# A change to a kernel

A Trainium2 kernel in Tile for eight cores. Each change is traced through the code before it is run; then its result is given, and at the end why.

## The inputs

From the reference program:

~~~python
kernel_name = 'mk_prb_d1_jaxref_r8_b2efb3'
~~~

The reference program's inputs, by name, type and shape, before any split over the cores:

~~~text
L0_attn_x: bfloat16 [8, 1024, 128]
L0_attn_ln_w: bfloat16 [128]
L0_attn_ln_b: bfloat16 [128]
L0_attn_W_in: bfloat16 [772, 128]
L0_attn_conv_w: bfloat16 [512, 4]
L0_attn_conv_b: bfloat16 [512]
L0_attn_dt_bias: bfloat16 [4]
L0_attn_A_log: bfloat16 [4]
L0_attn_D: bfloat16 [4]
L0_attn_rms_w: bfloat16 [256]
L0_attn_W_out: bfloat16 [128, 256]
L0_ffn_kernel_router_DE: bfloat16 [128, 8]
L0_ffn_kernel_gating_EDF: bfloat16 [8, 128, 256]
L0_ffn_kernel_up_EDF: bfloat16 [8, 128, 256]
L0_ffn_kernel_down_EFD: bfloat16 [8, 256, 128]
~~~

## The kernel

This version passes the check below.

~~~python
import concourse.bass as bass
from concourse import mybir
from concourse.replica_groups import (
    PhysicalAddress,
    get_dma_mask_from_physical,
    logical_to_physical_core_id,
)
F32 = mybir.dt.float32
BF16 = mybir.dt.bfloat16
ACT = mybir.ActivationFunctionType
ALU = mybir.AluOpType
AX = mybir.AxisListType
P = 128
NT = 8
H = 4
EPS = 1e-5
GROUPS = [list(range(8))]
def input_shard_spec():
    return {"L0_attn_x": (("core_a", "core_b", "hbm"), None, None)}
def kernel(tc, ins, outs):
    nc = tc.nc
    pe, dve, act, pool, sp = nc.tensor, nc.vector, nc.scalar, nc.gpsimd, nc.sync
    x_d = ins["L0_attn_x"]
    out_d = outs[0]
    with (
        tc.sbuf_pool(name="const", bufs=1) as cst,
        tc.sbuf_pool(name="work", bufs=3) as wk,
        tc.psum_pool(name="fp", bufs=4) as fpp,
        tc.psum_pool(name="sp", bufs=2) as spp,
        tc.psum_pool(name="acc", bufs=2) as accp,
    ):
        pid = sp.partition_id()
        def psf(shape, dt=F32, name="psf"):
            return fpp.tile(shape, dt, name=name, tag="psf")
        def pss(shape, dt=F32, name="pss"):
            return spp.tile(shape, dt, name=name, tag="pss")
        act.preload_act_table_set("natural_log_exp_and_others")
        x_t = cst.tile([P, NT, P], BF16, name="x_t")
        xv = x_d[0].rearrange("(q p j) d -> p q (j d)", p=P, j=2)
        for hf in range(2):
            sp.dma_start(out=x_t[:, 4 * hf : 4 * hf + 4, :].rearrange("p (q j) d -> p q (j d)", j=2),
                         in_=xv[:, 2 * hf : 2 * hf + 2, :])
        wxbc = cst.tile([P, 4, P], BF16, name="wxbc")
        sp.dma_start(out=wxbc[:], in_=ins["L0_attn_W_in"][256:768, :].rearrange("(c b) d -> c b d", b=4))
        cw = cst.tile([P, 4, 4], BF16, name="cw")
        act.dma_start(out=cw[:], in_=ins["L0_attn_conv_w"].rearrange("(c b) k -> c b k", b=4))
        wzr = cst.tile([P, 2, P], BF16, name="wzr")
        act.dma_start(out=wzr[:], in_=ins["L0_attn_W_in"][0:256, :].rearrange("(c b) d -> c b d", b=2))
        wdt = cst.tile([H, P], BF16, name="wdt")
        act.dma_start(out=wdt[:], in_=ins["L0_attn_W_in"][768:772, :])
        hv = cst.tile([P, 3, H], BF16, name="hv")
        hvk = ("L0_attn_dt_bias", "L0_attn_A_log", "L0_attn_D")
        lnw = cst.tile([P, 2], BF16, name="lnw")
        wr = cst.tile([P, 8], BF16, name="wr")
        sp.dma_start(out=wr[:], in_=ins["L0_ffn_kernel_router_DE"][:, :])
        act.dma_start(out=lnw[:, 0:1], in_=ins["L0_attn_ln_w"][:, None])
        sp.dma_start(out=lnw[:, 1:2], in_=ins["L0_attn_ln_b"][:, None])
        act.dma_start(out=hv[:, 0, :], in_=ins[hvk[0]][None, :].to_broadcast([P, H]))
        sp.dma_start(out=hv[:, 1, :], in_=ins[hvk[1]][None, :].to_broadcast([P, H]))
        wg = cst.tile([P, 8, 256], BF16, name="wg")
        wu = cst.tile([P, 8, 256], BF16, name="wu")
        wd = cst.tile([P, 8, 2, P], BF16, name="wd")
        ones_f = cst.tile([P, P], F32, name="ones_f")
        pool.memset(ones_f[:], 1.0)
        def tri(dt, op, sgn, name):
            t = cst.tile([P, P], dt, name=name)
            pool.affine_select(out=t[:], in_=ones_f[:], compare_op=op, fill=0.0, base=0,
                               pattern=[[sgn, P]], channel_multiplier=-sgn)
            return t
        ident = tri(BF16, ALU.is_equal, 1, "ident")
        sc = []
        for k in range(4):
            s_ = cst.tile([P, 4, P], BF16, name=f"sc{k}")
            pool.tensor_tensor(s_[:], wxbc[:], cw[:, :, k : k + 1].to_broadcast([P, 4, P]), op=ALU.mult)
            sc.append(s_)
        ones_b = cst.tile([P, P], BF16, name="ones_b")
        pool.memset(ones_b[:], 1.0)
        gt_b = tri(BF16, ALU.is_gt, -1, "gt_b")
        le_b = tri(BF16, ALU.is_ge, 1, "le_b")
        le_f = tri(F32, ALU.is_ge, 1, "le_f")
        gt_f = tri(F32, ALU.is_gt, -1, "gt_f")
        pool.dma_start(out=hv[:, 2, :], in_=ins[hvk[2]][None, :].to_broadcast([P, H]))
        cbias = cst.tile([P, 2], BF16, name="cbias")
        pool.dma_start(out=cbias[:], in_=ins["L0_attn_conv_b"][256:512].rearrange("(b c) -> c b", c=P))
        cbrow = cst.tile([1, 256], BF16, name="cbrow")
        pool.dma_start(out=cbrow[:], in_=ins["L0_attn_conv_b"][None, 0:256])
        rw = cst.tile([P, 2], BF16, name="rw")
        pool.dma_start(out=rw[:], in_=ins["L0_attn_rms_w"].rearrange("(b c) -> c b", c=P))
        wo = cst.tile([P, 256], BF16, name="wo")
        pool.dma_start(out=wo[:], in_=ins["L0_attn_W_out"][:, :])
        mhalf = cst.tile([P, 2], F32, name="mhalf")
        pool.memset(mhalf[:], -0.5)
        sp.dma_start(out=wg[:], in_=ins["L0_ffn_kernel_gating_EDF"].rearrange("e d f -> d e f"))
        sp.dma_start(out=wu[:], in_=ins["L0_ffn_kernel_up_EDF"].rearrange("e d f -> d e f"))
        sp.dma_start(out=wd[:], in_=ins["L0_ffn_kernel_down_EFD"].rearrange("e (f b) d -> f e b d", b=2))
        st = cst.tile([P, NT, 6], F32, name="st")
        mv = cst.tile([P, NT, 2], F32, name="mv")
        vv = cst.tile([P, 2, NT], F32, name="vv")
        rs12 = cst.tile([P, 2, NT], F32, name="rs12")
        nb = cst.tile([P, NT], F32, name="nb")
        xn = cst.tile([P, NT, P], BF16, name="xn")
        hs = cst.tile([P, NT, P], BF16, name="hs")
        rs1, rs2 = rs12[:, 0, :], rs12[:, 1, :]
        for hf in range(2):
            s4 = slice(4 * hf, 4 * hf + 4)
            for t in range(4 * hf, 4 * hf + 4):
                dve.bn_stats(out=st[:, t, :], in_=x_t[:, t, :])
            for t in range(4 * hf, 4 * hf + 4):
                dve.bn_aggr(out=mv[:, t, :], in_=st[:, t, :])
            dve.tensor_scalar(vv[:, 0, s4], mv[:, s4, 1], EPS, None, op0=ALU.add)
            dve.tensor_scalar(vv[:, 1, s4], mv[:, s4, 1], 1.0 + EPS, EPS * EPS, op0=ALU.mult, op1=ALU.add)
            act.activation(vv[:, :, s4], vv[:, :, s4], ACT.Ln)
            act.activation(rs12[:, :, s4], vv[:, :, s4], ACT.Exp, scale=-0.5)
        xT = cst.tile([P, NT * P], BF16, name="xT")
        px = psf([P, NT, P], BF16)
        for t in range(NT):
            pe.transpose(px[:, t, :], x_t[:, t, :], ident[:])
        act.copy(xT[:], px[:].rearrange("p a b -> p (a b)"))
        lnwf = cst.tile([P, 2], F32, name="lnwf")
        dve.tensor_copy(lnwf[:], lnw[:])
        hvf = cst.tile([P, 3, H], F32, name="hvf")
        dve.tensor_copy(hvf[:, 0:2], hv[:, 0:2])
        negA = cst.tile([P, H], F32, name="negA")
        act.activation(negA[:], hvf[:, 1, :], ACT.Exp)
        act.preload_act_table_set("softplus")
        hT = cst.tile([P, 3 + NT * P], BF16, name="hT")
        dve.memset(hT[:, 0:3], 0.0)
        xnT = cst.tile([P, NT * P], BF16, name="xnT")
        for hf in range(2):
            s4 = slice(4 * hf, 4 * hf + 4)
            ph = pss([P, 4, P], BF16)
            for t in range(4 * hf, 4 * hf + 4):
                dve.tensor_scalar(hs[:, t, :], x_t[:, t, :], mv[:, t, 0:1], rs2[:, t : t + 1],
                                  op0=ALU.subtract, op1=ALU.mult)
                pe.transpose(ph[:, t - 4 * hf, :], hs[:, t, :], ident[:])
            for q in range(2):
                o = 3 + 512 * hf + 256 * q
                dve.tensor_scalar(hT[:, o : o + 256].rearrange("p (a j) -> p j a", j=2),
                                  ph[:, 2 * q : 2 * q + 2, :], lnwf[:, 0:1], lnwf[:, 1:2],
                                  op0=ALU.mult, op1=ALU.add)
        dve.scalar_tensor_tensor(nb[:], mv[:, :, 0], -1.0, rs1, op0=ALU.mult, op1=ALU.mult)
        wdtT = cst.tile([P, H], BF16, name="wdtT")
        pdt = pss([P, H], BF16)
        pe.transpose(pdt[:, :], wdt[:], ident[0:H, 0:H])
        act.copy(wdtT[:], pdt[:, :])
        wkT = cst.tile([P, 4, 512], BF16, name="wkT")
        for k in range(4):
            pw = psf([P, 4, P], BF16)
            for b in range(4):
                pe.transpose(pw[:, b, :], sc[k][:, b, :], ident[:])
            act.copy(wkT[:, k, :].rearrange("p (c b) -> p b c", b=4), pw[:])
        wz = cst.tile([P, 256], BF16, name="wz")
        pz = pss([P, 2, P], BF16)
        for b in range(2):
            pe.transpose(pz[:, b, :], wzr[:, b, :], ident[:])
        act.copy(wz[:].rearrange("p (c b) -> p b c", b=2), pz[:])
        pd = pss([P, NT, H])
        for t in range(NT):
            pe.matmul(pd[:, t, :], lhsT=hT[:, 3 + t * P : 3 + (t + 1) * P], rhs=wdtT[:], start=True, stop=True)
        dtr = cst.tile([P, NT, H], F32, name="dtr")
        dve.tensor_tensor(dtr[:], pd[:], hvf[:, None, 0, :].to_broadcast([P, NT, H]), op=ALU.add)
        dts = cst.tile([P, NT, H], F32, name="dts")
        act.activation(dts[:], dtr[:], ACT.Softplus)
        act.preload_act_table_set("exp_and_others")
        a = cst.tile([P, NT, H], F32, name="a")
        dve.scalar_tensor_tensor(a[:], dts[:], -1.0, negA[:, None, :].to_broadcast([P, NT, H]),
                                 op0=ALU.mult, op1=ALU.mult)
        a_b = cst.tile([P, NT, H], BF16, name="a_b")
        dve.tensor_copy(a_b[:], a[:])
        af = a[:].rearrange("p c h -> p (c h)")
        pc = pss([P, 3, NT * H])
        pe.matmul(pc[:, 0, :], lhsT=le_f[:], rhs=af, start=True, stop=True)
        pe.matmul(pc[:, 1, :], lhsT=gt_f[:], rhs=af, start=True, stop=True)
        pe.matmul(pc[:, 2, :], lhsT=ones_f[:], rhs=af, start=True, stop=True)
        ea = cst.tile([P, 3, NT, H], F32, name="ea")
        act.activation(ea[:].rearrange("p k c h -> p (k c h)"), pc[:].rearrange("p k f -> p (k f)"), ACT.Exp)
        E_t = cst.tile([P, NT, H, P], BF16, name="E_t")
        for c in range(NT):
            R = wk.tile([P, H, P], BF16, name="R")
            if c % 3 == 2:
                pool.affine_select(out=R[:], in_=a[:, c, :, None].to_broadcast([P, H, P]), compare_op=ALU.is_ge,
                                   fill=0.0, base=0, pattern=[[0, H], [1, P]], channel_multiplier=-1)
            else:
                dve.tensor_tensor(R[:], le_b[:, None, :].to_broadcast([P, H, P]),
                                  a_b[:, c, :, None].to_broadcast([P, H, P]), op=ALU.mult)
            pD = pss([P, H * P])
            pe.matmul(pD[:], lhsT=gt_b[:], rhs=R[:].rearrange("p h l -> p (h l)"), start=True, stop=True)
            act.activation(E_t[:, c, :, :].rearrange("p h l -> p (h l)"), pD[:], ACT.Exp)
        pn = psf([P, NT, P], BF16)
        for t in range(NT):
            act.activation(xn[:, t, :], x_t[:, t, :], ACT.Identity, bias=nb[:, t : t + 1], scale=rs1[:, t : t + 1])
            pe.transpose(pn[:, t, :], xn[:, t, :], ident[:])
        act.copy(xnT[:], pn[:].rearrange("p a b -> p (a b)"))
        pr = psf([P, 9, 8])
        for t in range(NT):
            pe.matmul(pr[:, t, :], lhsT=xT[:, t * P : (t + 1) * P], rhs=wr[:], start=True, stop=True)
        pe.matmul(pr[:, 8, :], lhsT=ones_b[:], rhs=wr[:], start=True, stop=True)
        cs = cst.tile([P, 8], F32, name="cs")
        dve.tensor_copy(cs[:], pr[:, 8, :])
        lg = cst.tile([P, NT, 8], F32, name="lg")
        mcs = cst.tile([P, NT, 8], F32, name="mcs")
        dve.tensor_tensor(mcs[:], mv[:, :, 0:1].to_broadcast([P, NT, 8]),
                          cs[:, None, :].to_broadcast([P, NT, 8]), op=ALU.mult)
        dve.tensor_tensor(lg[:], pr[:, 0:8, :], mcs[:], op=ALU.subtract)
        dve.tensor_tensor(lg[:], lg[:], rs12[:, 0, :, None].to_broadcast([P, NT, 8]), op=ALU.mult)
        red = cst.tile([P, NT], F32, name="red")
        dve.reduce_max(red[:], lg[:], axis=AX.X)
        dve.tensor_tensor(lg[:], lg[:], red[:, :, None].to_broadcast([P, NT, 8]), op=ALU.subtract)
        pb = cst.tile([P, NT, 8], F32, name="pb")
        act.activation(pb[:], lg[:], ACT.Exp)
        sm = cst.tile([P, NT], F32, name="sm")
        dve.reduce_sum(sm[:], pb[:], axis=AX.X)
        dve.reciprocal(sm[:], sm[:])
        dve.tensor_tensor(pb[:], pb[:], sm[:, :, None].to_broadcast([P, NT, 8]), op=ALU.mult)
        m8 = cst.tile([P, NT, 8], F32, name="m8")
        for t in range(NT):
            dve.max(out=m8[:, t, :], in_=pb[:, t, :])
        mm = cst.tile([P, NT, 8], F32, name="mm")
        pool.memset(mm[:], -5.0)
        dve.tensor_copy(mm[:, :, 0:2], m8[:, :, 0:2])
        left = cst.tile([P, NT, 8], F32, name="left")
        for t in range(NT):
            dve.match_replace(out=left[:, t, :], in_to_replace=mm[:, t, :], in_values=pb[:, t, :], imm_value=-1.0)
        ew = cst.tile([P, NT, 8], F32, name="ew")
        dve.tensor_tensor(ew[:], pb[:], m8[:, :, 0:1].to_broadcast([P, NT, 8]), op=ALU.subtract)
        act.activation(ew[:], ew[:], ACT.Exp)
        dve.scalar_tensor_tensor(ew[:], left[:], -1.0, ew[:], op0=ALU.is_equal, op1=ALU.mult)
        dve.reduce_sum(sm[:], ew[:], axis=AX.X)
        dve.reciprocal(sm[:], sm[:])
        w_b = cst.tile([P, 8, NT], BF16, name="w_b")
        dve.tensor_tensor(w_b[:].rearrange("p e t -> p t e"), ew[:],
                          sm[:, :, None].to_broadcast([P, NT, 8]), op=ALU.mult)
        pwt = psf([64, P], BF16)
        pe.transpose(pwt[:], w_b[:].rearrange("p e t -> p (e t)"), ident[:])
        wT = cst.tile([64, P], BF16, name="wT")
        dve.tensor_copy(wT[:], pwt[:])
        w_dram = nc.dram_tensor("w_scratch", [64, P], BF16)
        sp.dma_start(out=w_dram[:, :], in_=wT[:])
        wb = cst.tile([P, 8, NT * P], BF16, name="wb")
        for hf in range(2):
            src = w_dram[:, :].rearrange("(e t) p -> e (t p)", e=8)[:, hf * 512 : (hf + 1) * 512]
            sp.dma_start(out=wb[:, :, hf * 512 : (hf + 1) * 512], in_=src[None, :, :].to_broadcast([P, 8, 512]))
        cbf = cst.tile([P, 2], F32, name="cbf")
        pool.tensor_copy(cbf[:], cbias[:])
        rwf = cst.tile([P, 2], F32, name="rwf")
        pool.tensor_copy(rwf[:], rw[:])
        pool.tensor_copy(hvf[:, 2], hv[:, 2])
        DI = cst.tile([P, H, P], BF16, name="DI")
        pool.tensor_tensor(DI[:], ident[:, None, :].to_broadcast([P, H, P]),
                           hvf[:, 2, :, None].to_broadcast([P, H, P]), op=ALU.mult)
        dd = cst.tile([P, NT, H], F32, name="dd")
        pool.tensor_tensor(dd[:], dts[:], ea[:, 1], op=ALU.mult)
        woT = cst.tile([P, 2, P], BF16, name="woT")
        def prep_wo():
            pwo = pss([P, 2, P], BF16)
            for b in range(2):
                pe.transpose(pwo[:, b, :], wo[:, b * P : (b + 1) * P], ident[:])
            for b in range(2):
                act.mul(woT[:, b, :], pwo[:, b, :], rwf[:, b : b + 1])
        bcT = cst.tile([P, 2, NT * P], BF16, name="bcT")
        X = cst.tile([P, NT, 256], BF16, name="X")
        sz = cst.tile([P, NT, 256], BF16, name="sz")
        Bt = cst.tile([P, NT, P], BF16, name="Bt")
        Gm = cst.tile([P, NT, P], BF16, name="Gm")
        Xdt = cst.tile([P, NT, H, 64], BF16, name="Xdt")
        Xdec = cst.tile([P, NT, H, 64], BF16, name="Xdec")
        def proj_bc(hf, b):
            pb_ = psf([P, 512])
            for k in range(4):
                pe.matmul(pb_[:], lhsT=wkT[:, k, 256 + b * P : 256 + (b + 1) * P],
                          rhs=hT[:, hf * 512 + k : hf * 512 + k + 512], start=(k == 0), stop=(k == 3))
            act.activation(bcT[:, b, hf * 512 : (hf + 1) * 512], pb_[:], ACT.Silu, bias=cbf[:, b : b + 1])
        def proj_x(t2):
            px2 = psf([P, 2, 256])
            for j in range(2):
                t = 2 * t2 + j
                for k in range(4):
                    pe.matmul(px2[:, j, :], lhsT=hT[:, t * P + k : t * P + k + P], rhs=wkT[:, k, 0:256],
                              start=(j == 0 and k == 0), stop=False, skip_group_check=True)
                pe.matmul(px2[:, j, :], lhsT=ones_b[0:1, :], rhs=cbrow[:], start=False, stop=True,
                          skip_group_check=True)
            act.activation(X[:, 2 * t2 : 2 * t2 + 2, :].rearrange("p a b -> p (a b)"),
                           px2[:].rearrange("p a b -> p (a b)"), ACT.Silu)
            for c in (2 * t2, 2 * t2 + 1):
                xc = X[:, c, :].rearrange("p (h q) -> p h q", h=H)
                pool.tensor_tensor(Xdt[:, c], xc, dts[:, c, :, None].to_broadcast([P, H, 64]), op=ALU.mult)
                if c < NT - 1:
                    pool.tensor_tensor(Xdec[:, c], xc, dd[:, c, :, None].to_broadcast([P, H, 64]), op=ALU.mult)
        def proj_z(t2):
            pz2 = psf([P, 2, 256])
            for j in range(2):
                t = 2 * t2 + j
                pe.matmul(pz2[:, j, :], lhsT=hT[:, 3 + t * P : 3 + t * P + P], rhs=wz[:], start=True, stop=True)
            act.activation(sz[:, 2 * t2 : 2 * t2 + 2, :].rearrange("p a b -> p (a b)"),
                           pz2[:].rearrange("p a b -> p (a b)"), ACT.Silu)
        def prep_g(hf):
            s4 = slice(4 * hf, 4 * hf + 4)
            pbt = pss([P, 4, P], BF16)
            for j in range(4):
                c = 4 * hf + j
                pe.transpose(pbt[:, j, :], bcT[:, 0, c * P : (c + 1) * P], ident[:])
            dve.tensor_copy(Bt[:, s4, :], pbt[:])
            pg = pss([P, 4, P])
            for j in range(4):
                c = 4 * hf + j
                pe.matmul(pg[:, j, :], lhsT=bcT[:, 0, c * P : (c + 1) * P], rhs=bcT[:, 1, c * P : (c + 1) * P],
                          start=True, stop=True)
            dve.tensor_tensor(Gm[:, s4, :], pg[:], le_b[:, None, :].to_broadcast([P, 4, P]), op=ALU.mult)
        S = cst.tile([P, H, 64], F32, name="S")
        Sb = cst.tile([P, NT, 256], BF16, name="Sb")
        y = cst.tile([P, NT, 256], BF16, name="y")
        yn = cst.tile([P, NT, 256], BF16, name="yn")
        ss = cst.tile([P, NT], F32, name="ss")
        rsy = cst.tile([P, NT], F32, name="rsy")
        ynT = cst.tile([P, 2, NT * P], BF16, name="ynT")
        def scan(c):
            M = wk.tile([P, H, P], BF16, name="M")
            dve.tensor_tensor(M[:], E_t[:, c], Gm[:, c, None, :].to_broadcast([P, H, P]), op=ALU.mult)
            pY = pss([P, 2, H, 64])
            if c > 0:
                pe.matmul(pY[:, 1].rearrange("p h q -> p (h q)"), lhsT=bcT[:, 1, c * P : (c + 1) * P],
                          rhs=Sb[:, c, :], start=True, stop=True, skip_group_check=True)
                yo = wk.tile([P, H, 64], BF16, name="yo")
                dve.tensor_tensor(yo[:], pY[:, 1], ea[:, 0, c, :, None].to_broadcast([P, H, 64]), op=ALU.mult)
            for h in range(H):
                pe.matmul(pY[:, 0, h, :], lhsT=DI[:, h, :], rhs=X[:, c, h * 64 : (h + 1) * 64],
                          start=(c == 0 and h == 0), stop=False, skip_group_check=True)
            for h in range(H):
                pe.matmul(pY[:, 0, h, :], lhsT=M[:, h, :], rhs=Xdt[:, c, h, :],
                          start=False, stop=(c == 0), skip_group_check=True)
            if c > 0:
                pe.matmul(pY[:, 0].rearrange("p h q -> p (h q)"), lhsT=ident[:],
                          rhs=yo[:].rearrange("p h q -> p (h q)"), start=False, stop=True, skip_group_check=True)
            if c < NT - 1:
                pS = pss([P, H, 64])
                pe.matmul(pS[:].rearrange("p h q -> p (h q)"), lhsT=Bt[:, c, :],
                          rhs=Xdec[:, c].rearrange("p h q -> p (h q)"), start=True, stop=True)
                if c == 0:
                    dve.tensor_copy(S[:], pS[:])
                else:
                    pool.tensor_tensor(S[:], S[:], ea[:, 2, c, :, None].to_broadcast([P, H, 64]), op=ALU.mult)
                    dve.tensor_tensor(S[:], S[:], pS[:], op=ALU.add)
                pool.tensor_copy(Sb[:, c + 1, :], S[:].rearrange("p h q -> p (h q)"))
            dve.tensor_tensor(y[:, c, :], pY[:, 0].rearrange("p h q -> p (h q)"), sz[:, c, :], op=ALU.mult)
            sq = wk.tile([P, 256], BF16, name="sq")
            act.activation(sq[:], y[:, c, :], ACT.Square, accum_out=ss[:, c : c + 1])
        def norm_y(q):
            s2 = slice(2 * q, 2 * q + 2)
            dve.tensor_scalar(rsy[:, s2], ss[:, s2], 1.0 / 256.0, EPS, op0=ALU.mult, op1=ALU.add)
            pool.tensor_tensor(rsy[:, s2], rsy[:, s2], mhalf[:], op=ALU.pow)
            py = pss([P, 2, 2, P], BF16)
            for c in (2 * q, 2 * q + 1):
                act.mul(yn[:, c, :], y[:, c, :], rsy[:, c : c + 1])
                for b in range(2):
                    pe.transpose(py[:, b, c - 2 * q, :], yn[:, c, b * P : (b + 1) * P], ident[:])
            dve.tensor_copy(ynT[:, :, q * 256 : (q + 1) * 256].rearrange("p b (a l) -> p b a l", a=2), py[:])
        accs = {}
        def ffn(q, e):
            sl = slice(q * 256, (q + 1) * 256)
            pool.tensor_tensor(wb[:, e, sl], wb[:, e, sl], xnT[:, sl], op=ALU.mult)
            pg = psf([P, 2, 256])
            pu = psf([P, 2, 256])
            for f in range(2):
                pe.matmul(pg[:, f, :], lhsT=wg[:, e, f::2], rhs=xnT[:, sl], start=True, stop=True)
            for f in range(2):
                pe.matmul(pu[:, f, :], lhsT=wu[:, e, f::2], rhs=wb[:, e, sl], start=True, stop=True)
            sg = wk.tile([P, 2, 256], BF16, name="sg")
            act.activation(sg[:].rearrange("p a b -> p (a b)"), pg[:].rearrange("p a b -> p (a b)"), ACT.Silu)
            hh = wk.tile([P, 2, 256], BF16, name="hh")
            dve.tensor_tensor(hh[:], sg[:], pu[:], op=ALU.mult)
            if e == 0:
                accs[q] = accp.tile([P, 4, P], F32, name="acc")
                for j in range(2):
                    for src in (xT, xnT):
                        pe.matmul(accs[q][:, j, :], lhsT=src[:, q * 256 + j * P : q * 256 + (j + 1) * P],
                                  rhs=ident[:], start=(j == 0 and src is xT), stop=False, skip_group_check=True)
            for f in range(2):
                for j in range(2):
                    pe.matmul(accs[q][:, j, :], lhsT=hh[:, f, j * P : (j + 1) * P], rhs=wd[:, e, f, :],
                              start=False, stop=False, skip_group_check=True)
        finA = cst.tile([P, 3, 256], BF16, name="finA")
        finB = cst.tile([P, 1, 256], BF16, name="finB")
        def finish(q):
            for j in range(2):
                for b in range(2):
                    pe.matmul(accs[q][:, j, :], lhsT=ynT[:, b, q * 256 + j : (q + 1) * 256 : 2], rhs=woT[:, b, :],
                              start=False, stop=(b == 1), skip_group_check=True)
            dst = finA[:, q, :] if q < 3 else finB[:, 0, :]
            act.copy(dst, accs[q][:, 0:2, :].rearrange("p a b -> p (a b)"))
        for hf in range(2):
            for b in range(2):
                proj_bc(hf, b)
            prep_g(hf)
            for t2 in (2 * hf, 2 * hf + 1):
                proj_x(t2)
                proj_z(t2)
        prep_wo()
        units = [(q, e) for q in range(4) for e in range(8)]
        u = 0
        for c in range(NT):
            scan(c)
            for _ in range(2):
                ffn(*units[u])
                u += 1
            if c % 2 == 1:
                norm_y(c // 2)
        finish(0)
        everyA = cst.tile([P, 8, 3, 256], BF16, name="everyA")
        everyB = cst.tile([P, 8, 1, 256], BF16, name="everyB")
        ov = out_d.rearrange("r (q p j) d -> p r q (j d)", p=P, j=2)
        for _ in range(8):
            ffn(*units[u])
            u += 1
        finish(1)
        finish(2)
        for _ in range(2):
            ffn(*units[u])
            u += 1
        with tc.collective(replica_groups=GROUPS, shared_outs=[everyA[:], everyB[:]], sems=2) as cc:
            def send(i, fin, every):
                for arm in tc.SwitchCoreId([mybir.EngineType.Pool], n=128):
                    me = arm.logical % 8
                    base = arm.logical - me
                    def phys(rank):
                        return logical_to_physical_core_id(base + rank, arm.node_id_4, trn_type="TRN2")
                    root = phys(0)
                    masks = {q: get_dma_mask_from_physical(phys(q), root) for q in range(1, 8)}
                    if me == 0:
                        if i == 0:
                            cc.wait_entry_barrier(synchronizes=[everyA[:], everyB[:]])
                        cc.wait_inc(cc.sems[i], sum(m.bit_count() for m in masks.values()), acquire=[every[:]])
                    else:
                        pa = PhysicalAddress.from_phys(root, node_id=arm.node_id_4)
                        cc.remote_dma(every[:, me].rearrange("p a b -> p (a b)"),
                                      fin[:].rearrange("p a b -> p (a b)"),
                                      remote_sem=cc.sems[i], pid=pa.pnc, routing_id=pa.rid,
                                      dma_engine_mask=masks[me])
            send(0, finA, everyA)
            for _ in range(6):
                ffn(*units[u])
                u += 1
            finish(3)
            with tc.If(pid == 0):
                sp.dma_start(out=ov[:, 0, 0:3, :], in_=finA[:])
                for q in range(1, 8):
                    sp.dma_start(out=ov[:, q, 0:3, :], in_=everyA[:, q])
            send(1, finB, everyB)
            with tc.If(pid == 0):
                sp.dma_start(out=ov[:, 0, 3, :], in_=finB[:, 0])
                sp.dma_start(out=ov[:, 1:8, 3, :], in_=everyB[:, 1:8, 0])
~~~

## The check

Each version is built for the chip and then run in the instruction-level simulator with its race detector on. The run must end, and the outputs must be finite and agree with the reference within bounds. A version can fail by a data race, a semaphore race, a deadlock, NaN or inf, wrong values, a read of memory that it has not written, or a refusal by the build. The simulator fills memory that was never written with NaN and refuses most reads of bytes that still belong to an earlier tile. Tile gives a tile its slot at its first write; tiles of one tag take their slots in the order in which the code first writes them, while other ready work may be reordered; a deadlock over slots is found when the kernel is built.

## Change 1, to the kernel above

~~~diff
--- before.py
+++ after.py
@@ -45,18 +45,15 @@
         cw = cst.tile([P, 4, 4], BF16, name="cw")
         act.dma_start(out=cw[:], in_=ins["L0_attn_conv_w"].rearrange("(c b) k -> c b k", b=4))
         wzr = cst.tile([P, 2, P], BF16, name="wzr")
-        act.dma_start(out=wzr[:], in_=ins["L0_attn_W_in"][0:256, :].rearrange("(c b) d -> c b d", b=2))
         wdt = cst.tile([H, P], BF16, name="wdt")
+        wr = cst.tile([P, 8], BF16, name="wr")
+        act.dma_start(out=wr[:], in_=ins["L0_ffn_kernel_router_DE"][:, :])
         act.dma_start(out=wdt[:], in_=ins["L0_attn_W_in"][768:772, :])
+        sp.dma_start(out=wzr[:], in_=ins["L0_attn_W_in"][0:256, :].rearrange("(c b) d -> c b d", b=2))
+        lnw = cst.tile([P, 2], BF16, name="lnw")
+        sp.dma_start(out=lnw[:, 0:1], in_=ins["L0_attn_ln_w"][:, None])
         hv = cst.tile([P, 3, H], BF16, name="hv")
         hvk = ("L0_attn_dt_bias", "L0_attn_A_log", "L0_attn_D")
-        lnw = cst.tile([P, 2], BF16, name="lnw")
-        wr = cst.tile([P, 8], BF16, name="wr")
-        sp.dma_start(out=wr[:], in_=ins["L0_ffn_kernel_router_DE"][:, :])
-        act.dma_start(out=lnw[:, 0:1], in_=ins["L0_attn_ln_w"][:, None])
-        sp.dma_start(out=lnw[:, 1:2], in_=ins["L0_attn_ln_b"][:, None])
-        act.dma_start(out=hv[:, 0, :], in_=ins[hvk[0]][None, :].to_broadcast([P, H]))
-        sp.dma_start(out=hv[:, 1, :], in_=ins[hvk[1]][None, :].to_broadcast([P, H]))
         wg = cst.tile([P, 8, 256], BF16, name="wg")
         wu = cst.tile([P, 8, 256], BF16, name="wu")
         wd = cst.tile([P, 8, 2, P], BF16, name="wd")
@@ -68,28 +65,26 @@
                                pattern=[[sgn, P]], channel_multiplier=-sgn)
             return t
         ident = tri(BF16, ALU.is_equal, 1, "ident")
+        pool.dma_start(out=hv[:, 1, :], in_=ins[hvk[1]][None, :].to_broadcast([P, H]))
+        pool.dma_start(out=lnw[:, 1:2], in_=ins["L0_attn_ln_b"][:, None])
+        pool.dma_start(out=hv[:, 0, :], in_=ins[hvk[0]][None, :].to_broadcast([P, H]))
         sc = []
         for k in range(4):
             s_ = cst.tile([P, 4, P], BF16, name=f"sc{k}")
-            pool.tensor_tensor(s_[:], wxbc[:], cw[:, :, k : k + 1].to_broadcast([P, 4, P]), op=ALU.mult)
             sc.append(s_)
+        cwf = cst.tile([P, 4, 4], F32, name="cwf")
+        for k in range(1, 4):
+            pool.tensor_tensor(sc[k][:], wxbc[:], cw[:, :, k : k + 1].to_broadcast([P, 4, P]), op=ALU.mult)
         ones_b = cst.tile([P, P], BF16, name="ones_b")
         pool.memset(ones_b[:], 1.0)
         gt_b = tri(BF16, ALU.is_gt, -1, "gt_b")
         le_b = tri(BF16, ALU.is_ge, 1, "le_b")
         le_f = tri(F32, ALU.is_ge, 1, "le_f")
         gt_f = tri(F32, ALU.is_gt, -1, "gt_f")
-        pool.dma_start(out=hv[:, 2, :], in_=ins[hvk[2]][None, :].to_broadcast([P, H]))
-        cbias = cst.tile([P, 2], BF16, name="cbias")
-        pool.dma_start(out=cbias[:], in_=ins["L0_attn_conv_b"][256:512].rearrange("(b c) -> c b", c=P))
-        cbrow = cst.tile([1, 256], BF16, name="cbrow")
-        pool.dma_start(out=cbrow[:], in_=ins["L0_attn_conv_b"][None, 0:256])
-        rw = cst.tile([P, 2], BF16, name="rw")
-        pool.dma_start(out=rw[:], in_=ins["L0_attn_rms_w"].rearrange("(b c) -> c b", c=P))
-        wo = cst.tile([P, 256], BF16, name="wo")
-        pool.dma_start(out=wo[:], in_=ins["L0_attn_W_out"][:, :])
         mhalf = cst.tile([P, 2], F32, name="mhalf")
         pool.memset(mhalf[:], -0.5)
+        mm = cst.tile([P, NT, 8], F32, name="mm")
+        pool.memset(mm[:], -5.0)
         sp.dma_start(out=wg[:], in_=ins["L0_ffn_kernel_gating_EDF"].rearrange("e d f -> d e f"))
         sp.dma_start(out=wu[:], in_=ins["L0_ffn_kernel_up_EDF"].rearrange("e d f -> d e f"))
         sp.dma_start(out=wd[:], in_=ins["L0_ffn_kernel_down_EFD"].rearrange("e (f b) d -> f e b d", b=2))
@@ -97,101 +92,75 @@
         mv = cst.tile([P, NT, 2], F32, name="mv")
         vv = cst.tile([P, 2, NT], F32, name="vv")
         rs12 = cst.tile([P, 2, NT], F32, name="rs12")
-        nb = cst.tile([P, NT], F32, name="nb")
         xn = cst.tile([P, NT, P], BF16, name="xn")
         hs = cst.tile([P, NT, P], BF16, name="hs")
         rs1, rs2 = rs12[:, 0, :], rs12[:, 1, :]
+        xT = cst.tile([P, NT * P], BF16, name="xT")
+        lnwf = cst.tile([P, 2], F32, name="lnwf")
+        hvf = cst.tile([P, 3, H], F32, name="hvf")
+        negA = cst.tile([P, H], F32, name="negA")
+        hT = cst.tile([P, 3 + NT * P], BF16, name="hT")
+        xnT = cst.tile([P, NT * P], BF16, name="xnT")
+        wkT = cst.tile([P, 4, 512], BF16, name="wkT")
+        wdtT = cst.tile([P, H], BF16, name="wdtT")
+        wz = cst.tile([P, 256], BF16, name="wz")
+        dve.memset(hT[:, 0:3], 0.0)
+        early = tc.manual_schedule(engines={mybir.EngineType.Activation, mybir.EngineType.DVE})
+        early.__enter__()
         for hf in range(2):
             s4 = slice(4 * hf, 4 * hf + 4)
+            px = psf([P, 4, P], BF16)
             for t in range(4 * hf, 4 * hf + 4):
                 dve.bn_stats(out=st[:, t, :], in_=x_t[:, t, :])
+                pe.transpose(px[:, t - 4 * hf, :], x_t[:, t, :], ident[:])
             for t in range(4 * hf, 4 * hf + 4):
                 dve.bn_aggr(out=mv[:, t, :], in_=st[:, t, :])
             dve.tensor_scalar(vv[:, 0, s4], mv[:, s4, 1], EPS, None, op0=ALU.add)
             dve.tensor_scalar(vv[:, 1, s4], mv[:, s4, 1], 1.0 + EPS, EPS * EPS, op0=ALU.mult, op1=ALU.add)
+            act.copy(xT[:, hf * 512 : (hf + 1) * 512], px[:].rearrange("p a b -> p (a b)"))
             act.activation(vv[:, :, s4], vv[:, :, s4], ACT.Ln)
             act.activation(rs12[:, :, s4], vv[:, :, s4], ACT.Exp, scale=-0.5)
-        xT = cst.tile([P, NT * P], BF16, name="xT")
-        px = psf([P, NT, P], BF16)
-        for t in range(NT):
-            pe.transpose(px[:, t, :], x_t[:, t, :], ident[:])
-        act.copy(xT[:], px[:].rearrange("p a b -> p (a b)"))
-        lnwf = cst.tile([P, 2], F32, name="lnwf")
+        dve.tensor_copy(cwf[:], cw[:])
+        dve.tensor_copy(hvf[:, 0:2], hv[:, 0:2])
         dve.tensor_copy(lnwf[:], lnw[:])
-        hvf = cst.tile([P, 3, H], F32, name="hvf")
-        dve.tensor_copy(hvf[:, 0:2], hv[:, 0:2])
-        negA = cst.tile([P, H], F32, name="negA")
+        for b in range(4):
+            dve.tensor_scalar_mul(sc[0][:, b, :], wxbc[:, b, :], cwf[:, b, 0:1])
         act.activation(negA[:], hvf[:, 1, :], ACT.Exp)
         act.preload_act_table_set("softplus")
-        hT = cst.tile([P, 3 + NT * P], BF16, name="hT")
-        dve.memset(hT[:, 0:3], 0.0)
-        xnT = cst.tile([P, NT * P], BF16, name="xnT")
-        for hf in range(2):
-            s4 = slice(4 * hf, 4 * hf + 4)
+        pdt = pss([P, H], BF16)
+        pe.transpose(pdt[:, :], wdt[:], ident[0:H, 0:H])
+        act.copy(wdtT[:], pdt[:, :])
+        pz = pss([P, 2, P], BF16)
+        for b in range(2):
+            pe.transpose(pz[:, b, :], wzr[:, b, :], ident[:])
+        act.copy(wz[:].rearrange("p (c b) -> p b c", b=2), pz[:])
+        def wk_fold(k):
+            pw = psf([P, 4, P], BF16)
+            for b in range(4):
+                pe.transpose(pw[:, b, :], sc[k][:, b, :], ident[:])
+            act.copy(wkT[:, k, :].rearrange("p (c b) -> p b c", b=4), pw[:])
+        wk_fold(0)
+        for hf in range(2):
             ph = pss([P, 4, P], BF16)
             for t in range(4 * hf, 4 * hf + 4):
                 dve.tensor_scalar(hs[:, t, :], x_t[:, t, :], mv[:, t, 0:1], rs2[:, t : t + 1],
                                   op0=ALU.subtract, op1=ALU.mult)
                 pe.transpose(ph[:, t - 4 * hf, :], hs[:, t, :], ident[:])
-            for q in range(2):
-                o = 3 + 512 * hf + 256 * q
-                dve.tensor_scalar(hT[:, o : o + 256].rearrange("p (a j) -> p j a", j=2),
-                                  ph[:, 2 * q : 2 * q + 2, :], lnwf[:, 0:1], lnwf[:, 1:2],
-                                  op0=ALU.mult, op1=ALU.add)
-        dve.scalar_tensor_tensor(nb[:], mv[:, :, 0], -1.0, rs1, op0=ALU.mult, op1=ALU.mult)
-        wdtT = cst.tile([P, H], BF16, name="wdtT")
-        pdt = pss([P, H], BF16)
-        pe.transpose(pdt[:, :], wdt[:], ident[0:H, 0:H])
-        act.copy(wdtT[:], pdt[:, :])
-        wkT = cst.tile([P, 4, 512], BF16, name="wkT")
-        for k in range(4):
-            pw = psf([P, 4, P], BF16)
-            for b in range(4):
-                pe.transpose(pw[:, b, :], sc[k][:, b, :], ident[:])
-            act.copy(wkT[:, k, :].rearrange("p (c b) -> p b c", b=4), pw[:])
-        wz = cst.tile([P, 256], BF16, name="wz")
-        pz = pss([P, 2, P], BF16)
-        for b in range(2):
-            pe.transpose(pz[:, b, :], wzr[:, b, :], ident[:])
-        act.copy(wz[:].rearrange("p (c b) -> p b c", b=2), pz[:])
+            if hf == 1:
+                for q in range(2):
+                    o = 3 + 256 * q
+                    dve.tensor_scalar(hT[:, o : o + 256].rearrange("p (a j) -> p j a", j=2),
+                                      ph0[:, 2 * q : 2 * q + 2, :], lnwf[:, 0:1], lnwf[:, 1:2],
+                                      op0=ALU.mult, op1=ALU.add)
+            ph0 = ph
+        wk_fold(1)
+        for q in range(2):
+            act.activation(hT[:, 515 + 256 * q : 515 + 256 * (q + 1)].rearrange("p (a j) -> p j a", j=2),
+                           ph0[:, 2 * q : 2 * q + 2, :], ACT.Identity, bias=lnwf[:, 1:2], scale=lnwf[:, 0:1])
         pd = pss([P, NT, H])
         for t in range(NT):
             pe.matmul(pd[:, t, :], lhsT=hT[:, 3 + t * P : 3 + (t + 1) * P], rhs=wdtT[:], start=True, stop=True)
-        dtr = cst.tile([P, NT, H], F32, name="dtr")
-        dve.tensor_tensor(dtr[:], pd[:], hvf[:, None, 0, :].to_broadcast([P, NT, H]), op=ALU.add)
-        dts = cst.tile([P, NT, H], F32, name="dts")
-        act.activation(dts[:], dtr[:], ACT.Softplus)
-        act.preload_act_table_set("exp_and_others")
-        a = cst.tile([P, NT, H], F32, name="a")
-        dve.scalar_tensor_tensor(a[:], dts[:], -1.0, negA[:, None, :].to_broadcast([P, NT, H]),
-                                 op0=ALU.mult, op1=ALU.mult)
-        a_b = cst.tile([P, NT, H], BF16, name="a_b")
-        dve.tensor_copy(a_b[:], a[:])
-        af = a[:].rearrange("p c h -> p (c h)")
-        pc = pss([P, 3, NT * H])
-        pe.matmul(pc[:, 0, :], lhsT=le_f[:], rhs=af, start=True, stop=True)
-        pe.matmul(pc[:, 1, :], lhsT=gt_f[:], rhs=af, start=True, stop=True)
-        pe.matmul(pc[:, 2, :], lhsT=ones_f[:], rhs=af, start=True, stop=True)
-        ea = cst.tile([P, 3, NT, H], F32, name="ea")
-        act.activation(ea[:].rearrange("p k c h -> p (k c h)"), pc[:].rearrange("p k f -> p (k f)"), ACT.Exp)
-        E_t = cst.tile([P, NT, H, P], BF16, name="E_t")
-        for c in range(NT):
-            R = wk.tile([P, H, P], BF16, name="R")
-            if c % 3 == 2:
-                pool.affine_select(out=R[:], in_=a[:, c, :, None].to_broadcast([P, H, P]), compare_op=ALU.is_ge,
-                                   fill=0.0, base=0, pattern=[[0, H], [1, P]], channel_multiplier=-1)
-            else:
-                dve.tensor_tensor(R[:], le_b[:, None, :].to_broadcast([P, H, P]),
-                                  a_b[:, c, :, None].to_broadcast([P, H, P]), op=ALU.mult)
-            pD = pss([P, H * P])
-            pe.matmul(pD[:], lhsT=gt_b[:], rhs=R[:].rearrange("p h l -> p (h l)"), start=True, stop=True)
-            act.activation(E_t[:, c, :, :].rearrange("p h l -> p (h l)"), pD[:], ACT.Exp)
-        pn = psf([P, NT, P], BF16)
-        for t in range(NT):
-            act.activation(xn[:, t, :], x_t[:, t, :], ACT.Identity, bias=nb[:, t : t + 1], scale=rs1[:, t : t + 1])
-            pe.transpose(pn[:, t, :], xn[:, t, :], ident[:])
-        act.copy(xnT[:], pn[:].rearrange("p a b -> p (a b)"))
-        pr = psf([P, 9, 8])
+        pr = pss([P, 9, 8])
         for t in range(NT):
             pe.matmul(pr[:, t, :], lhsT=xT[:, t * P : (t + 1) * P], rhs=wr[:], start=True, stop=True)
         pe.matmul(pr[:, 8, :], lhsT=ones_b[:], rhs=wr[:], start=True, stop=True)
@@ -206,30 +175,66 @@
         red = cst.tile([P, NT], F32, name="red")
         dve.reduce_max(red[:], lg[:], axis=AX.X)
         dve.tensor_tensor(lg[:], lg[:], red[:, :, None].to_broadcast([P, NT, 8]), op=ALU.subtract)
+        dtr = cst.tile([P, NT, H], F32, name="dtr")
+        dve.tensor_tensor(dtr[:], pd[:], hvf[:, None, 0, :].to_broadcast([P, NT, H]), op=ALU.add)
+        dts = cst.tile([P, NT, H], F32, name="dts")
+        act.activation(dts[:], dtr[:], ACT.Softplus)
+        act.preload_act_table_set("exp_and_others")
+        a = cst.tile([P, NT, H], F32, name="a")
+        dve.scalar_tensor_tensor(a[:], dts[:], -1.0, negA[:, None, :].to_broadcast([P, NT, H]),
+                                 op0=ALU.mult, op1=ALU.mult)
+        a_b = cst.tile([P, NT, H], BF16, name="a_b")
+        dve.tensor_copy(a_b[:], a[:])
+        Rs = []
+        for c in range(NT):
+            R = cst.tile([P, H, P], BF16, name=f"R{c}")
+            Rs.append(R)
+        for c in (0, 2, 4, 5, 7):
+            pool.affine_select(out=Rs[c][:], in_=a[:, c, :, None].to_broadcast([P, H, P]), compare_op=ALU.is_ge,
+                               fill=0.0, base=0, pattern=[[0, H], [1, P]], channel_multiplier=-1)
+        for c in (1, 3):
+            dve.tensor_tensor(Rs[c][:], le_b[:, None, :].to_broadcast([P, H, P]),
+                              a_b[:, c, :, None].to_broadcast([P, H, P]), op=ALU.mult)
+        af = a[:].rearrange("p c h -> p (c h)")
+        pc = pss([P, 3, NT * H])
+        pe.matmul(pc[:, 0, :], lhsT=le_f[:], rhs=af, start=True, stop=True)
+        pe.matmul(pc[:, 1, :], lhsT=gt_f[:], rhs=af, start=True, stop=True)
+        pe.matmul(pc[:, 2, :], lhsT=ones_f[:], rhs=af, start=True, stop=True)
+        ea = cst.tile([P, 3, NT, H], F32, name="ea")
+        E_t = cst.tile([P, NT, H, P], BF16, name="E_t")
         pb = cst.tile([P, NT, 8], F32, name="pb")
+        sm = cst.tile([P, NT], F32, name="sm")
+        m8 = cst.tile([P, NT, 8], F32, name="m8")
+        left = cst.tile([P, NT, 8], F32, name="left")
+        ew = cst.tile([P, NT, 8], F32, name="ew")
         act.activation(pb[:], lg[:], ACT.Exp)
-        sm = cst.tile([P, NT], F32, name="sm")
+        act.activation(ea[:].rearrange("p k c h -> p (k c h)"), pc[:].rearrange("p k f -> p (k f)"), ACT.Exp)
         dve.reduce_sum(sm[:], pb[:], axis=AX.X)
         dve.reciprocal(sm[:], sm[:])
         dve.tensor_tensor(pb[:], pb[:], sm[:, :, None].to_broadcast([P, NT, 8]), op=ALU.mult)
-        m8 = cst.tile([P, NT, 8], F32, name="m8")
         for t in range(NT):
             dve.max(out=m8[:, t, :], in_=pb[:, t, :])
-        mm = cst.tile([P, NT, 8], F32, name="mm")
-        pool.memset(mm[:], -5.0)
+        dve.tensor_tensor(ew[:], pb[:], m8[:, :, 0:1].to_broadcast([P, NT, 8]), op=ALU.subtract)
         dve.tensor_copy(mm[:, :, 0:2], m8[:, :, 0:2])
-        left = cst.tile([P, NT, 8], F32, name="left")
         for t in range(NT):
             dve.match_replace(out=left[:, t, :], in_to_replace=mm[:, t, :], in_values=pb[:, t, :], imm_value=-1.0)
-        ew = cst.tile([P, NT, 8], F32, name="ew")
-        dve.tensor_tensor(ew[:], pb[:], m8[:, :, 0:1].to_broadcast([P, NT, 8]), op=ALU.subtract)
-        act.activation(ew[:], ew[:], ACT.Exp)
+        for c in range(NT):
+            pD = (psf if c % 2 else pss)([P, H * P])
+            pe.matmul(pD[:], lhsT=gt_b[:], rhs=Rs[c][:].rearrange("p h l -> p (h l)"), start=True, stop=True)
+            act.activation(E_t[:, c, :, :].rearrange("p h l -> p (h l)"), pD[:], ACT.Exp)
+            if c == 3:
+                act.activation(ew[:], ew[:], ACT.Exp)
+            if c in (4, 5):
+                wk_fold(c - 2)
+        act.preload_act_table_set("silu_and_others")
         dve.scalar_tensor_tensor(ew[:], left[:], -1.0, ew[:], op0=ALU.is_equal, op1=ALU.mult)
         dve.reduce_sum(sm[:], ew[:], axis=AX.X)
         dve.reciprocal(sm[:], sm[:])
         w_b = cst.tile([P, 8, NT], BF16, name="w_b")
         dve.tensor_tensor(w_b[:].rearrange("p e t -> p t e"), ew[:],
                           sm[:, :, None].to_broadcast([P, NT, 8]), op=ALU.mult)
+        dve.tensor_tensor(Rs[6][:], le_b[:, None, :].to_broadcast([P, H, P]),
+                          a_b[:, 6, :, None].to_broadcast([P, H, P]), op=ALU.mult)
         pwt = psf([64, P], BF16)
         pe.transpose(pwt[:], w_b[:].rearrange("p e t -> p (e t)"), ident[:])
         wT = cst.tile([64, P], BF16, name="wT")
@@ -240,6 +245,23 @@
         for hf in range(2):
             src = w_dram[:, :].rearrange("(e t) p -> e (t p)", e=8)[:, hf * 512 : (hf + 1) * 512]
             sp.dma_start(out=wb[:, :, hf * 512 : (hf + 1) * 512], in_=src[None, :, :].to_broadcast([P, 8, 512]))
+        for hf in range(2):
+            pn = psf([P, 4, P], BF16)
+            for t in range(4 * hf, 4 * hf + 4):
+                dve.tensor_scalar(xn[:, t, :], x_t[:, t, :], mv[:, t, 0:1], rs1[:, t : t + 1],
+                                  op0=ALU.subtract, op1=ALU.mult)
+                pe.transpose(pn[:, t - 4 * hf, :], xn[:, t, :], ident[:])
+            dve.tensor_copy(xnT[:, hf * 512 : (hf + 1) * 512], pn[:].rearrange("p a b -> p (a b)"))
+        early.__exit__(None, None, None)
+        cbias = cst.tile([P, 2], BF16, name="cbias")
+        pool.dma_start(out=cbias[:], in_=ins["L0_attn_conv_b"][256:512].rearrange("(b c) -> c b", c=P))
+        cbrow = cst.tile([1, 256], BF16, name="cbrow")
+        pool.dma_start(out=cbrow[:], in_=ins["L0_attn_conv_b"][None, 0:256])
+        pool.dma_start(out=hv[:, 2, :], in_=ins[hvk[2]][None, :].to_broadcast([P, H]))
+        wo = cst.tile([P, 256], BF16, name="wo")
+        pool.dma_start(out=wo[:], in_=ins["L0_attn_W_out"][:, :])
+        rw = cst.tile([P, 2], BF16, name="rw")
+        pool.dma_start(out=rw[:], in_=ins["L0_attn_rms_w"].rearrange("(b c) -> c b", c=P))
         cbf = cst.tile([P, 2], F32, name="cbf")
         pool.tensor_copy(cbf[:], cbias[:])
         rwf = cst.tile([P, 2], F32, name="rwf")
@@ -306,7 +328,6 @@
                 pe.matmul(pg[:, j, :], lhsT=bcT[:, 0, c * P : (c + 1) * P], rhs=bcT[:, 1, c * P : (c + 1) * P],
                           start=True, stop=True)
             dve.tensor_tensor(Gm[:, s4, :], pg[:], le_b[:, None, :].to_broadcast([P, 4, P]), op=ALU.mult)
-        S = cst.tile([P, H, 64], F32, name="S")
         Sb = cst.tile([P, NT, 256], BF16, name="Sb")
         y = cst.tile([P, NT, 256], BF16, name="y")
         yn = cst.tile([P, NT, 256], BF16, name="yn")
@@ -332,15 +353,15 @@
                 pe.matmul(pY[:, 0].rearrange("p h q -> p (h q)"), lhsT=ident[:],
                           rhs=yo[:].rearrange("p h q -> p (h q)"), start=False, stop=True, skip_group_check=True)
             if c < NT - 1:
-                pS = pss([P, H, 64])
-                pe.matmul(pS[:].rearrange("p h q -> p (h q)"), lhsT=Bt[:, c, :],
-                          rhs=Xdec[:, c].rearrange("p h q -> p (h q)"), start=True, stop=True)
-                if c == 0:
-                    dve.tensor_copy(S[:], pS[:])
-                else:
-                    pool.tensor_tensor(S[:], S[:], ea[:, 2, c, :, None].to_broadcast([P, H, 64]), op=ALU.mult)
-                    dve.tensor_tensor(S[:], S[:], pS[:], op=ALU.add)
-                pool.tensor_copy(Sb[:, c + 1, :], S[:].rearrange("p h q -> p (h q)"))
+                pS = pss([P, 256])
+                pe.matmul(pS[:], lhsT=Bt[:, c, :], rhs=Xdec[:, c].rearrange("p h q -> p (h q)"),
+                          start=True, stop=(c == 0))
+                if c > 0:
+                    Sd = wk.tile([P, H, 64], BF16, name="Sd")
+                    pool.tensor_tensor(Sd[:], Sb[:, c, :].rearrange("p (h q) -> p h q", h=H),
+                                       ea[:, 2, c, :, None].to_broadcast([P, H, 64]), op=ALU.mult)
+                    pe.matmul(pS[:], lhsT=ident[:], rhs=Sd[:].rearrange("p h q -> p (h q)"), start=False, stop=True)
+                act.copy(Sb[:, c + 1, :], pS[:])
             dve.tensor_tensor(y[:, c, :], pY[:, 0].rearrange("p h q -> p (h q)"), sz[:, c, :], op=ALU.mult)
             sq = wk.tile([P, 256], BF16, name="sq")
             act.activation(sq[:], y[:, c, :], ACT.Square, accum_out=ss[:, c : c + 1])
@@ -350,14 +371,17 @@
             pool.tensor_tensor(rsy[:, s2], rsy[:, s2], mhalf[:], op=ALU.pow)
             py = pss([P, 2, 2, P], BF16)
             for c in (2 * q, 2 * q + 1):
-                act.mul(yn[:, c, :], y[:, c, :], rsy[:, c : c + 1])
+                dve.tensor_scalar_mul(yn[:, c, :], y[:, c, :], rsy[:, c : c + 1])
                 for b in range(2):
                     pe.transpose(py[:, b, c - 2 * q, :], yn[:, c, b * P : (b + 1) * P], ident[:])
             dve.tensor_copy(ynT[:, :, q * 256 : (q + 1) * 256].rearrange("p b (a l) -> p b a l", a=2), py[:])
         accs = {}
         def ffn(q, e):
             sl = slice(q * 256, (q + 1) * 256)
-            pool.tensor_tensor(wb[:, e, sl], wb[:, e, sl], xnT[:, sl], op=ALU.mult)
+            if q < 2:
+                dve.tensor_tensor(wb[:, e, sl], wb[:, e, sl], xnT[:, sl], op=ALU.mult)
+            else:
+                pool.tensor_tensor(wb[:, e, sl], wb[:, e, sl], xnT[:, sl], op=ALU.mult)
             pg = psf([P, 2, 256])
             pu = psf([P, 2, 256])
             for f in range(2):
~~~

### Trace

1. The hunks in order.
 - Loads: `wr` moves to the act queue, `wzr` and `lnw[:, 0:1]` to sp; `hv[:, 0]`, `hv[:, 1]` and `lnw[:, 1:2]` move to pool, after `ident`.
 - `sc[0]` moves from pool to DVE through the new `cwf`. `mm` and its memset move up. `hv[:, 2]`, `cbias`, `cbrow`, `rw` and `wo` move down.
 - `nb` goes. `early = tc.manual_schedule(...)` now covers Activation and DVE for the prologue.
 - `px` becomes two half tiles (psf). `pdt`, `pz` and `wk_fold` move ahead of the `ph` tiles; the second half of `hT` is written by ACT.
 - `pr` changes tag from psf to pss, and the router maths moves before `dtr`.
 - `R` (work, 3 bufs) becomes `R0`..`R7` in `const`, with new writers; `pD` alternates pss and psf.
 - `xn`/`xnT` moves after the `wb` loads, on DVE.
 - `scan`: `S` goes, the state accumulates in `pS`, and `Sd` is new. `yn` moves to DVE, as does the `wb` product for q < 2.

2. Loads. `cwf` is written by `dve.tensor_copy(cwf[:], cw[:])` before the four `tensor_scalar_mul` calls that read `cwf[:, b, 0:1]`. `lnwf` and `hvf[:, 0:2]` are copied after all their DMAs are traced. `hvf[:, 2]` is still copied on pool after its own, moved, DMA. `cbf`, `rwf` and `woT` come after the moved `cbias`, `rw` and `wo`. `cbrow` is read only in `proj_x`, later still. `sc[0]` is written by DVE before `wk_fold(0)`; `sc[1..3]` by pool before their folds. These close.

3. Does any use of `nb` or `S` survive? `xn` now computes `(x - mean) * rs1` with `op0=ALU.subtract, op1=ALU.mult` from `mv` and `rs1`, which equals the former scale and bias. `S` appeared only inside `scan`, and each line there has been replaced. Closed.

4. PSUM pool count: 4 psf, 2 pss and 2 acc buffers, one bank each, give 8, unchanged. The pss first-write order in the prologue is `pdt`, `pz`, `ph` (hf 0), `ph` (hf 1), `pd`, `pr`, `pc`, then `pD` for c = 0, 2, 4, 6.
 - `ph` hf 0 takes the bank of `pdt` after `act.copy(wdtT...)`; hf 1 takes the bank of `pz` after the `wz` copy. Both copies stand earlier in ACT order.
 - `pd` waits for the DVE reads of `ph0`, traced under `if hf == 1`, where `ph0` is still the hf 0 tile. Those reads follow the hs writes for t = 4..7, which need only the second bank. No cycle.
 - `pr` waits for the two ACT Identity calls. `pc` needs the bank of `pd` or that of `pr`; it reads `a`, hence waits for `dtr`, which follows the router lines in DVE order, and by then both banks are free. No cycle.
 - The first `pD` takes the other of these two banks; the last read of `pr` is the `lg` subtract, that of `pd` is `dtr`.

5. Could the fixed ACT and DVE orders deadlock? ACT order after `dts`: `pb` Exp, `ea` Exp, `E_t` 0..3, `ew` Exp, `E_t` 4, `wk_fold(2)`, `E_t` 5, `wk_fold(3)`, `E_t` 6, 7. The `ew` Exp needs the DVE subtract that follows `dve.max`, and that needs only `pb`. `E_t` 1 and 3 need R1 and R3, which DVE writes before the `sm` lines. No circular wait appears.

6. Who writes each `Rs[c]`, and where? Pool: `for c in (0, 2, 4, 5, 7):`, five tiles. DVE: `for c in (1, 3):`, two tiles. That makes 0, 1, 2, 3, 4, 5, 7; index 6 is absent from both. The only writer of the eighth is `dve.tensor_tensor(Rs[6][:], le_b[:, None, :]...`, placed after `w_b`.

7. Who reads `Rs[6]`? The loop `for c in range(NT):` issues `pe.matmul(pD[:], lhsT=gt_b[:], rhs=Rs[c][:]...` for c = 0 to 7, and the loop stands before `act.preload_act_table_set("silu_and_others")`, hence before the `Rs[6]` write. Trips c = 0, 3 and 5 read tiles written above. Trip c = 6 reads a tile to which nothing has yet been written. Trip c = 7 reads a pool-written tile.

8. Can scheduling put the late write ahead of the read? Dependencies are taken from the access history in the order of the code. For `Rs[6]` the read comes first, so the later write is only a write-after-read: it must wait for the matmul, never the reverse. Nothing earlier in the code supplies a read-after-write edge. The `const` slot of `R6` has also not been given at the read, since a tile gets its slot at its first write. The name `R6` is separate from `R0`..`R5`, so it shares no slot with an older tile. The suspicion does not close: the matmul for c = 6 reads memory never written, on every schedule.

9. Consequence if the read were let through: NaN enters `pD`, then `E_t[:, 6]`, then `M` in `scan(6)` and `y[:, 6]`. The read itself comes first.

10. Remaining places. `scan`: at c = 0 `start=True, stop=True` on `pS`; for c > 0 the first matmul has `start=True, stop=False` and the `ident` matmul of `Sd` has `start=False, stop=True` over the same columns. As the Trainium skill's PSUM page has it, a matmul without `first_mm` adds where the bit is set, so the sum is right. `Sb[:, c]` is written by `act.copy` in trip c - 1, and the first read is at c = 1. Nothing reads `Sb[:, 0]`, because `pY[:, 1]` and `Sd` are both under `c > 0`. `pY` and `pS` fill the two pss banks as before.

11. Operands: `Sd` is pool on SBUF only (`Sb`, `ea`). GpSimd cannot touch PSUM, and no new pool line does. `wb` for q < 2 on DVE is SBUF only. `tensor_scalar_mul` takes fp32 `[P, 1]` scalars from `rsy` and `cwf`. ACT tables: Exp for `ew` is issued before the silu preload, and Copy and Identity are cheap functions. The const growth, five more KiB of R net with `S` removed, is small. These close.

12. Weighing. One fault stands, certain on every schedule: the c = 6 matmul reads `Rs[6]` ahead of its only write. The forecast is a read of never-written memory. A NaN appearing from the same read is second, and a refusal or stall over the slotless tile at build is third.

Verdict before the run: it reads memory that it has not written, or goes out of bounds (chance of passing: 3 in 100).

### Result

The version read memory that it had not written, or went out of bounds.

~~~text
concourse.bass_interp.WorkerFailure: Worker process crashed during simulation: 1 (exit code 1), 2 (exit code 1), 3 (exit code 1), 4 (exit code 1), 5 (exit code 1), 6 (exit code 1), 7 (exit code 1), 8 (exit code 1)
Worker 1 raised RuntimeError: Attempt to read data for sbuf tensor R6_311 (id: 60) accessed memory that's uninitialized
(The other workers' errors are in this exception's `raised`, and on stderr.)
~~~

## Trying a fix

Steps 6 to 8 already found it: the message's uninitialized sbuf tensor `R6_311` is `Rs[6]`, read by the trip c = 6 matmul before its sole write after `w_b`. The repair must supply that write ahead of the trip c = 6 matmul, and the DVE loop over `(1, 3)` is a fitting place.

~~~diff
--- before.py
+++ after.py
@@ -193,5 +193,5 @@
             pool.affine_select(out=Rs[c][:], in_=a[:, c, :, None].to_broadcast([P, H, P]), compare_op=ALU.is_ge,
                                fill=0.0, base=0, pattern=[[0, H], [1, P]], channel_multiplier=-1)
-        for c in (1, 3):
+        for c in (1, 3, 6):
             dve.tensor_tensor(Rs[c][:], le_b[:, None, :].to_broadcast([P, H, P]),
                               a_b[:, c, :, None].to_broadcast([P, H, P]), op=ALU.mult)
@@ -234,6 +234,4 @@
         dve.tensor_tensor(w_b[:].rearrange("p e t -> p t e"), ew[:],
                           sm[:, :, None].to_broadcast([P, NT, 8]), op=ALU.mult)
-        dve.tensor_tensor(Rs[6][:], le_b[:, None, :].to_broadcast([P, H, P]),
-                          a_b[:, 6, :, None].to_broadcast([P, H, P]), op=ALU.mult)
         pwt = psf([64, P], BF16)
         pe.transpose(pwt[:], w_b[:].rearrange("p e t -> p (e t)"), ident[:])
~~~

All eight `Rs` tiles are now written before the loop that reads them: pool five, DVE three. The moved product needs only `le_b` and `a_b`, both ready by then, so the fixed DVE order gains no wait on ACT or PSUM. SBUF stays the same, since `R6` was counted already. What remains is a second fault that the early crash hid, for instance in the collective or the bf16 state; the trace found none. Chance of passing: 92 in 100.

The patched version passed the check.

The run confirms that the c = 6 matmul now has a written operand and that no second fault stood behind it in the simulator; the patched version was not run on a chip. The patch cures the fault and adds no more order than needed. It gives up only the late place of the `R6` product, which now precedes the router's `sm` lines in the fixed DVE order; just before the `pD` loop would also do.

## Why change 1 failed

The rule that decides the case comes from the tracing order: dependencies follow the order in which accesses are traced, so a write traced after a read can only be made to wait for it.

A chip would be harmed too (not run): the matmul would take whatever bytes lie there, `E_t[:, 6]` would be wrong, and `scan(6)` would use it. In the kernel before the change, each trip wrote its own `R` just ahead of its matmul, which protected this read.

The trace in hindsight. Steps 6 to 8 decided it, and they hold.

Step 11 is false: "five more KiB of R net with `S` removed". Eight tiles of 4 x 128 bf16 take 8192 bytes per partition against 3072 for the three `R` buffers, which alone is 5120; removing `S` (1024) leaves 4096. The new tag `Sd` (three buffers of 512, 1536) and `cwf` (64) are further growth before padding, and dropping `nb` saves 32.

Step 1 is false where it says that `wk_fold` moves ahead of the `ph` tiles: only `wk_fold(0)` does, `wk_fold(1)` stands after them, and folds 2 and 3 stand in the `pD` loop. It also overstates the router move: only the lines up to the subtraction of `red` from `lg` stand before `dtr`, and `pb` and the lines after it follow.

Step 3 is false in "`S` appeared only inside `scan`": its `cst.tile` line stood outside, and the change deletes that line too, so the step's conclusion holds.

Step 4 is false where it says that the `hs` writes for t = 4..7 "need only the second bank": they write SBUF and need no bank, and it is the transposes after them that write the second bank, so its conclusion holds.

Step 12 ranked a build refusal third; the run reached the simulator, so the build accepted the read of `Rs[6]` ahead of its only write.

To carry over. When a loop that made and used a tile per trip is split into separate writer loops and a reader loop, list the indices each writer covers and check that every one is written, in code order, before the reader's trip for it.
